# A change to a kernel

A Trainium2 kernel in raw Bass. Each change is traced through the code before it is run; then its result is given, and at the end why.

## The inputs

From the reference program:

~~~python
kernel_name = 'mk_hybrid_d2_jaxref_r8_84f127'
~~~

The reference program's inputs, by name, type and shape:

~~~text
L0_attn_a_x: float32 [2, 1024, 128]
L0_attn_a_x_r: float32 [128]
L0_attn_a_x_w: float32 [128]
L0_attn_a_x_k: float32 [128]
L0_attn_a_x_v: float32 [128]
L0_attn_a_x_a: float32 [128]
L0_attn_a_x_b: float32 [128]
L0_attn_a_x_g: float32 [128]
L0_attn_a_W_r: float32 [128, 128]
L0_attn_a_W_w: float32 [128, 128]
L0_attn_a_W_k: float32 [128, 128]
L0_attn_a_W_v: float32 [128, 128]
L0_attn_a_W_a: float32 [128, 128]
L0_attn_a_W_b: float32 [128, 128]
L0_attn_a_W_g: float32 [128, 128]
L0_attn_a_W_o: float32 [128, 128]
L0_attn_a_b_o: float32 [128]
L0_attn_a_gn_w: float32 [128]
L0_attn_a_gn_b: float32 [128]
L0_attn_b_gamma1: float32 [128]
L0_attn_b_beta1: float32 [128]
L0_attn_b_wq: float32 [128, 16, 8]
L0_attn_b_wk: float32 [128, 16, 8]
L0_attn_b_wv: float32 [128, 16, 8]
L0_attn_b_wo: float32 [16, 8, 128]
L0_attn_b_w1: float32 [128, 512]
L0_attn_b_b1: float32 [512]
L0_attn_b_w2: float32 [512, 128]
L0_attn_b_b2: float32 [128]
L0_ffn_W_router: float32 [128, 4]
L0_ffn_W1: float32 [4, 128, 512]
L0_ffn_b1: float32 [4, 512]
L0_ffn_Wo: float32 [512, 128]
L0_ffn_bo: float32 [128]
L0_ffn_ln_gamma: float32 [128]
L0_ffn_ln_beta: float32 [128]
L1_attn_a_Wq: bfloat16 [1024, 128]
L1_attn_a_bq: bfloat16 [1024]
L1_attn_a_Wk: bfloat16 [1024, 128]
L1_attn_a_bk: bfloat16 [1024]
L1_attn_a_Wv: bfloat16 [1024, 128]
L1_attn_a_bv: bfloat16 [1024]
L1_attn_a_Wo: bfloat16 [128, 1024]
L1_attn_a_bo: bfloat16 [128]
L1_attn_b_in_proj_w: float32 [128, 544]
L1_attn_b_conv_k: float32 [4, 1, 544]
L1_attn_b_conv_b: float32 [544]
L1_attn_b_theta: float32 [1, 1, 32, 8, 1]
L1_attn_b_decay_slopes: float32 [28]
L1_attn_b_anchor_slopes: float32 [4]
L1_attn_b_score_scale: float32 [32]
L1_attn_b_deriv_logits: float32 [3]
L1_attn_b_W_re: float32 [8, 8]
L1_attn_b_W_im: float32 [8, 8]
L1_attn_b_norm_scale: float32 [16]
L1_attn_b_out_proj_w: float32 [256, 128]
L1_ffn_Wq: float32 [128, 2560]
L1_ffn_Wkv: float32 [128, 5120]
L1_ffn_Ws: float32 [128, 40]
L1_ffn_Wd: float32 [128, 40]
L1_ffn_Wo: float32 [64, 640]
~~~

## The kernel

This version passes the check below. Parts that the changes do not touch are left out, as marked.

~~~python
from contextlib import ExitStack, contextmanager
import concourse.bass as bass
import numpy as np
from concourse import mybir
F32 = mybir.dt.float32
BF16 = mybir.dt.bfloat16
ALU = mybir.AluOpType
ACT = mybir.ActivationFunctionType
AX = mybir.AxisListType
P = 128
BATCH = 2
SEQ = 1024
TOKENS = BATCH * SEQ
TILES = TOKENS // P
CHUNK = 512
CHUNKS = TOKENS // CHUNK
class Chain:
    def __init__(self, eng, sem):
        self.eng, self.sem, self.n, self.at = eng, sem, 0, 0
# ... lines 20 to 25 left out
        before = self.n
# ... lines 27 to 31 left out
        self.at = 0
class Core:
    def __init__(self, nc, dram, ctx):
        self.nc, self.dram = nc, dram
        self.in_use = []
        sb = lambda name, shape, dt=F32: ctx.enter_context(nc.sbuf_tensor(name, shape, dt))
        self.x = sb("residual", [P, TILES, P])
        self.xn = sb("normed", [P, TILES, P])
        self.xt = sb("normed_t", [P, TOKENS])
        self.ident = sb("identity", [P, P])
        self.banks = ctx.enter_context(nc.psum_tensor("banks", [P, 8, CHUNK], F32))
        self.ps = [self.banks[:, i, :] for i in range(8)]
    def semaphore(self, ctx, name):
        handle = ctx.enter_context(self.nc.semaphore(name))
        self.in_use.append(handle)
        return handle
# ... lines 48 to 55 left out
    def row(self, ap, tiles=TILES):
        return ap.unsqueeze(1).to_broadcast([P, tiles, ap.shape[-1]])
    def col(self, ap, n=P):
        return ap.unsqueeze(2).to_broadcast([P, ap.shape[1], n])
# ... lines 60 to 82 left out
def act_copy_transposed(core, act, dst, full, empty, turn=0):
# ... lines 84 to 90 left out
        block = core.block(ctx)
# ... lines 92 to 96 left out
def store_stage(core):
    nc = core.nc
    with nc.semaphore("result_out") as stored, nc.Block() as block:
# ... lines 100 to 103 left out
def rwkv_stage(core):
    nc, d = core.nc, core.dram
    H, K = 16, 8
    STEPS = 64
# ... lines 108 to 116 left out
        sb = lambda name, shape, dt=F32: ctx.enter_context(nc.sbuf_tensor(tag + name, shape, dt))
        sem = lambda name: core.semaphore(ctx, tag + name)
        weights = sb("weights", [P, 8, P])
        mix = sb("mix", [P, 7])
        bo, gn = sb("bo", [P, P]), sb("gn", [P, 2])
# ... lines 122 to 139 left out
        square = flat_yr[:, 0:2048].rearrange("p (t c) -> p t c", c=P)
# ... lines 141 to 143 left out
        loads = sem("loads")
        var_ready, rstd_ready, normed = sem("var_ready"), sem("rstd_ready"), sem("normed")
        xt_full, xt_copied = sem("xt_full"), sem("xt_copied")
        mixed_ready, proj_full, proj_ready = sem("mixed_ready"), sem("proj_full"), sem("proj_ready")
# ... lines 148 to 150 left out
        yr_ready, v_full, kv_ready, o_full, o_copied = (sem(n) for n in ("yr_ready", "v_full", "kv_ready", "o_full", "o_copied"))
# ... lines 152 to 156 left out
        dve_step, pool_step = sem("dve_step"), sem("pool_step")
        LOADS = 13
# ... lines 159 to 161 left out
        block = core.block(ctx)
# ... lines 163 to 203 left out
            def output(i, row):
                ins = mm(core.ps[4 + row // K][:, 0:256], pick[:, row % K, :], yr[:, i, :, :, row].rearrange("p s c -> p c s"),
                         start=(row % K == 0), stop=(row % K == K - 1))
                if row % K == K - 1:
                    ins.then_inc(o_full, 1)
# ... lines 209 to 295 left out
            def copy_outputs(q):
                for i, dst in enumerate((o, yc)):
                    act.wait_ge(o_full, q * 2 + i + 5)
                    nc.scalar.copy(dst[:, :, bass.ds(q * BLOCK, BLOCK)], core.ps[4 + i][:, 0:256].rearrange("p (c s) -> p c s", s=BLOCK)).then_inc(o_copied, 1)
# ... lines 300 to 437 left out
def routed_ffn_stage(core, tag):
    nc, d = core.nc, core.dram
    E, I = 4, 512
    IB = I // P
    with ExitStack() as ctx:
        sb = lambda name, shape, dt=F32: ctx.enter_context(nc.sbuf_tensor(tag + name, shape, dt))
        sem = lambda name: core.semaphore(ctx, tag + name)
# ... lines 445 to 447 left out
        wo = sb("wo", [P, IB, P])
        bo, gamma, beta = sb("bo", [P, P]), sb("gamma", [P, P]), sb("beta", [P, P])
        square = sb("square", [P, TILES, P])
# ... lines 451 to 458 left out
        loads = sem("loads")
        var_ready, rstd_ready, normed = sem("var_ready"), sem("rstd_ready"), sem("normed")
        xt_full, xt_copied = sem("xt_full"), sem("xt_copied")
# ... lines 462 to 464 left out
        y_full, y_free = sem("y_full"), sem("y_free")
        dve_step, act_step, pool_step = sem("dve_step"), sem("act_step"), sem("pool_step")
        logits, hot_ps, y_ps = core.ps[2], core.ps[3], core.ps[4]
        block = core.block(ctx)
# ... lines 469 to 534 left out
        def _(dve):
# ... lines 536 to 553 left out
            with step.loop(CHUNKS, 2) as c:
                dve.wait_ge(y_full, c + 1)
                part = y[:, bass.ds(c * 4, 4), :]
# ... lines 557 to 565 left out
def linear_attention_stage(core):
    nc, d = core.nc, core.dram
    H, M, F = 16, 8, 512
    FB = F // P
    STAB = 0.001
    KV = P + H
    tag = "la_"
    with ExitStack() as ctx:
        sb = lambda name, shape, dt=F32: ctx.enter_context(nc.sbuf_tensor(tag + name, shape, dt))
        sem = lambda name: core.semaphore(ctx, tag + name)
        wq, wkv, wo = sb("wq", [P, P]), sb("wkv", [P, 2 * P]), sb("wo", [P, P])
        w1, b1, w2, b2 = sb("w1", [P, F]), sb("b1", [P, FB]), sb("w2", [P, FB, P]), sb("b2", [P, P])
        gamma, beta, head = sb("gamma", [P, P]), sb("beta", [P, P]), sb("head", [P, H])
        square = sb("square", [P, TILES, P])
# ... lines 580 to 585 left out
        recip = sb("recip", [P, TILES, H])
# ... lines 587 to 590 left out
        loads = sem("loads")
        var_ready, rstd_ready, ln_ready = sem("var_ready"), sem("rstd_ready"), sem("ln_ready")
        xt_full, xt_copied = sem("xt_full"), sem("xt_copied")
        q_full, q_ready = sem("q_full"), sem("q_ready")
        kv_full, k_ready, v_ready = sem("kv_full"), sem("k_ready"), sem("v_ready")
# ... lines 596 to 599 left out
        y_full, y_ready, y_read = sem("y_full"), sem("y_ready"), sem("y_read")
        dve_step, out_gelu = sem("dve_step"), sem("out_gelu")
        block = core.block(ctx)
# ... lines 603 to 612 left out
        def _(pe):
# ... lines 614 to 621 left out
            for g in range(TILES // 2):
# ... lines 623 to 625 left out
                for t in range(2):
                    at = (2 * g + t) * P
# ... lines 628 to 638 left out
            for g in range(TILES // 2):
# ... lines 640 to 642 left out
                for t in range(2):
                    at = (2 * g + t) * P
# ... lines 645 to 649 left out
            for g in range(CHUNKS):
                if g >= 2:
                    pe.wait_ge(add_ready, g - 1)
                for t in range(4):
                    at = (4 * g + t) * P
# ... lines 655 to 672 left out
        def _(act):
# ... lines 674 to 689 left out
            for g in range(CHUNKS):
                act.wait_ge(y_ready, g + 1)
                part = y[:, 4 * g:4 * g + 4, :]
                nc.scalar.activation(part, part, ACT.Gelu).then_inc(out_gelu, 1)
        @block.vector
        def _(dve):
# ... lines 696 to 717 left out
            for g in range(TILES // 2):
                dve.wait_ge(att_full, g + 1)
                part = core.ps[2 + g % 2][:, 0:2 * KV].rearrange("p (t n) -> p t n", t=2)
# ... lines 721 to 734 left out
            for g in range(CHUNKS):
                dve.wait_ge(y_full, g + 1)
                part = y[:, 4 * g:4 * g + 4, :]
# ... lines 738 to 740 left out
            for g in range(CHUNKS):
                dve.wait_ge(out_gelu, g + 1)
                part = slice(4 * g, 4 * g + 4)
                step(v.tensor_tensor(core.x[:, part], core.x[:, part], y[:, part], ALU.add))
class HeadPair:
    T = SEQ // P
    SLOTS = 2 * T
    def __init__(self, core, ctx, tag):
        nc = self.nc = core.nc
        self.core = core
        sb = lambda name, shape, dt=F32: ctx.enter_context(nc.sbuf_tensor(tag + name, shape, dt))
        sem = lambda name: core.semaphore(ctx, tag + name)
        self.qz, self.kt = sb("q_z", [P, 2, SEQ]), sb("k_t", [P, SEQ])
        self.v = sb("v", [P, self.T, 2, 65])
        self.v_hi, self.v_lo = sb("v_hi", [P, self.T, 2, 65], BF16), sb("v_lo", [P, self.T, 2, 65], BF16)
        self.negmax = sb("negmax", [P, 2])
        self.p = sb("p", [P, 2, SEQ])
        self.p_hi, self.p_lo = sb("p_hi", [P, 2, SEQ], BF16), sb("p_lo", [P, 2, SEQ], BF16)
        self.recip = sb("recip", [P, 2])
        self.o = sb("o", [P, self.T, 2, 64])
        self.s_full = sem("s_full")
        self.max_ready = sem("max_ready")
        self.exp_done = sem("exp_done")
        self.pt_full = sem("pt_full")
        self.hi_ready = sem("hi_ready")
        self.lo_ready = sem("lo_ready")
        self.v_split = sem("v_split")
        self.v_split_hi = sem("v_split_hi")
        self.av_done = sem("av_done")
        self.o_ready = sem("o_ready")
        self.recip_ready = sem("recip_ready")
    def pe_seed(self, pe):
        pe.sem_inc(self.pt_full, 4)
        pe.sem_inc(self.av_done, 2)
    def act_seed(self, act):
        act.sem_inc(self.exp_done, 2)
    def dve_seed(self, dve):
        dve.sem_inc(self.lo_ready, 2)
        dve.sem_inc(self.o_ready, 2)
    def pe_wait_pair(self, pe, pair, slot0, tile0):
        if pair == 0:
            pe.wait_ge(self.exp_done, slot0 + 2)
        elif pair == 2:
            pe.wait_ge(self.lo_ready, slot0 * 2 + 2)
        elif pair == 3:
            pe.wait_ge(self.o_ready, tile0 + 2)
    def pe(self, pe, slot0, tile0, unit, banks_free=None):
        nc, core = self.nc, self.core
        def scores(i):
            t, h = i // 2, i % 2
            pe.wait_ge(self.exp_done, slot0 + i + 1)
            for half in range(2):
                ins = nc.tensor.matmul(core.ps[2 * h + half], self.qz[:, h, t * P:(t + 1) * P],
                                       self.kt[:, half * CHUNK:(half + 1) * CHUNK], start=True, stop=True)
            ins.then_inc(self.s_full, 1)
        def transpose(i):
            pe.wait_ge(self.exp_done, slot0 + i + 3)
            for g in range(2):
                pe.wait_ge(self.lo_ready, (slot0 + i) * 2 + g + 1)
                for j in range(4):
                    k = 4 * g + j
                    ins = nc.tensor.transpose(core.ps[4 + g][:, j * P:(j + 1) * P], self.p[:, i % 2, k * P:(k + 1) * P],
                                              core.ident[:])
                ins.then_inc(self.pt_full, 1)
        def values(i):
            t, h = i // 2, i % 2
            pe.wait_ge(self.lo_ready, (slot0 + i) * 2 + 4)
            if h == 0:
                pe.wait_ge(self.o_ready, tile0 + t + 1)
            out = core.ps[6 + t % 2][:, h * 65:(h + 1) * 65]
            for k in range(self.T):
                block = slice(k * P, (k + 1) * P)
                for n, (p, v) in enumerate(((self.p_hi, self.v_hi), (self.p_hi, self.v_lo), (self.p_lo, self.v_hi))):
                    ins = nc.tensor.matmul(out, p[:, h, block], v[:, k, h, :], start=(k == 0 and n == 0),
                                           stop=(k == self.T - 1 and n == 2))
            ins.then_inc(self.av_done, 1)
        for i in range(self.SLOTS + 2):
            if i < self.SLOTS:
                scores(i)
            if i == 1 and banks_free:
                pe.wait_ge(*banks_free)
            if 1 <= i <= self.SLOTS:
                transpose(i - 1)
            if i >= 2:
                if i == 2:
                    pe.wait_ge(self.v_split, unit + 1)
                values(i - 2)
    def act(self, act, slot0):
        nc, core = self.nc, self.core
        for i in range(self.SLOTS + 1):
            if i >= 1:
                h = (i - 1) % 2
                act.wait_ge(self.av_done, slot0 + i)
                for g in range(2):
                    act.wait_ge(self.pt_full, (slot0 + i - 1) * 2 + g + 5)
                    nc.scalar.copy(self.p_hi[:, h, g * CHUNK:(g + 1) * CHUNK], core.ps[4 + g]).then_inc(self.hi_ready, 1)
            if i < self.SLOTS:
                h = i % 2
                act.wait_ge(self.max_ready, slot0 + i + 1)
                act.wait_ge(self.pt_full, (slot0 + i) * 2 + 2)
                nc.scalar.activation(self.p[:, h, :], core.banks[:, 2 * h:2 * h + 2, :], ACT.Exp,
                                     bias=self.negmax[:, h:h + 1]).then_inc(self.exp_done, 1)
    def dve(self, dve, slot0, tile0):
        nc, core = self.nc, self.core
        for i in range(self.SLOTS + 2):
            if i < self.SLOTS:
                h = i % 2
                dve.wait_ge(self.s_full, slot0 + i + 1)
                nc.vector.tensor_reduce(self.negmax[:, h:h + 1], core.banks[:, 2 * h:2 * h + 2, :], AX.XY, ALU.max,
                                        negate=True).then_inc(self.max_ready, 1)
            if 1 <= i <= self.SLOTS:
                h = (i - 1) % 2
                for g in range(2):
                    part = slice(g * CHUNK, (g + 1) * CHUNK)
                    dve.wait_ge(self.hi_ready, (slot0 + i - 1) * 2 + g + 1)
                    nc.vector.tensor_tensor(self.p_lo[:, h, part], core.ps[4 + g], self.p_hi[:, h, part],
                                            ALU.subtract).then_inc(self.lo_ready, 1)
            if i >= 3 and i % 2:
                t = (i - 3) // 2
                dve.wait_ge(self.av_done, slot0 + 2 * t + 4)
                o = core.ps[6 + t % 2][:, 0:130].rearrange("p (h c) -> p h c", h=2)
                nc.vector.reciprocal(self.recip[:], o[:, :, 64]).then_inc(self.recip_ready, 1)
                dve.wait_ge(self.recip_ready, tile0 + t + 1)
                nc.vector.tensor_tensor(self.o[:, t], o[:, :, 0:64], core.col(self.recip[:], 64),
                                        ALU.mult).then_inc(self.o_ready, 1)
    def act_split_values(self, act, slot0, ready):
        act.wait_ge(*ready)
        act.wait_ge(self.av_done, slot0 + 2)
        self.nc.scalar.copy(self.v_hi[:], self.v[:]).then_inc(self.v_split_hi, 1)
# ... lines 870 to 1046 stand in the diff
    PAIRS = H // 2
    ED = E * D
    ROWS_OUT = (P, P, ED - 2 * P)
    with ExitStack() as ctx:
        sb = lambda name, shape, dt=F32: ctx.enter_context(nc.sbuf_tensor(tag + name, shape, dt))
        sem = lambda name: core.semaphore(ctx, tag + name)
        w = sb("w", [P, 3, H, ED])
        w_gate = sb("w_gate", [P, 2 * H * E])
        wo = sb("wo", [P, 3, P])
        stat = sb("stat", [P, 4, TILES])
        gate = sb("gate", [P, 2, TILES, H, E])
        mask = sb("mask", [P, 2, TILES, H, E])
        scratch = sb("scratch", [P, 8 * ED])
        square = scratch[:, 0:TILES * P].rearrange("p (t c) -> p t c", c=P)
# ... lines 1061 to 1067 left out
        hp = HeadPair(core, ctx, tag)
        loads = sem("loads")
        var_ready, rstd_ready, normed = sem("var_ready"), sem("rstd_ready"), sem("normed")
        xt_full, xt_copied = sem("xt_full"), sem("xt_copied")
        gates_full, gates_ready = sem("gates_full"), sem("gates_ready")
        proj_full = sem("proj_full")
        product_ready = sem("product_ready")
        tok_ready = sem("tok_ready")
        v_ready = sem("v_ready")
        qk_full, qk_ready = sem("qk_full"), sem("qk_ready")
        zt_full, zt_ready = sem("zt_full"), sem("zt_ready")
        y_full, y_added = sem("y_full"), sem("y_added")
        dve_step, pool_step, z_ready = sem("dve_step"), sem("pool_step"), sem("z_ready")
        GB = 6
        block = core.block(ctx)
        @block.sync
        def _(sp):
            for dst, src in ((w[:].rearrange("p k h n -> p k (h n)"), d["ex_w"].rearrange("k c n -> c k n")), (w_gate[:], d["ex_gate"]),
                             (wo[:, 0:2, :], d["ex_wo"][0:256, :].rearrange("(j p) c -> p j c", p=P)),
                             (wo[0:64, 2, :], d["ex_wo"][256:320, :])):
                sp.dma_start(dst, src).then_inc(loads, 16)
        @block.tensor
        def _(pe):
            pe_transpose_tiles(core, pe, core.xn, (normed, 1), xt_full, (xt_copied, 0))
            pe.wait_ge(xt_copied, CHUNKS)
            pe.wait_ge(loads, 4 * 16)
            for t in range(TILES):
                ins = nc.tensor.matmul(core.ps[2 + t // GB][:, (t % GB) * 80:(t % GB + 1) * 80], core.xt[:, t * P:(t + 1) * P],
# ... lines 1096 to 1099 left out
            with pe.Fori(0, PAIRS) as pair:
                for b in range(BATCH):
                    u = pair * BATCH + b
                    turn = u * hp.T
                    for t in range(hp.T):
                        for kind in range(3):
                            n = t * 3 + kind
                            if n < 4:
                                hp.pe_wait_pair(pe, n, turn * 2, turn)
# ... lines 1109 to 1114 left out
                            ins.then_inc(proj_full, 1)
# ... lines 1116 to 1123 left out
                    pe.wait_ge(qk_ready, u * 4 + 4)
                    hp.pe(pe, turn * 2, turn, u)
            pe.wait_ge(z_ready, 1)
            for t in range(TILES + 1):
# ... lines 1128 to 1133 left out
                if t >= 1:
                    pe.wait_ge(zt_ready, t)
                    if t >= 3:
                        pe.wait_ge(y_added, t - 2)
# ... lines 1138 to 1140 left out
                    ins.then_inc(y_full, 1)
        @block.scalar
        def _(act):
# ... lines 1144 to 1154 left out
            with act.Fori(0, PAIRS) as pair:
                for b in range(BATCH):
                    u = pair * BATCH + b
                    for g in range(4):
                        act.wait_ge(qk_full, u * 4 + g + 1)
                        chunk = slice((g % 2) * CHUNK, (g % 2 + 1) * CHUNK)
                        if g < 2:
                            for h in range(2):
                                rows = slice(64 * h, 64 * h + 64)
# ... lines 1164 to 1166 left out
                        ins.then_inc(qk_ready, 1)
# ... lines 1168 to 1175 left out
        def _(pool):
            g = nc.gpsimd
            step = Chain(pool, pool_step)
            with step.loop(PAIRS, BATCH * (16 * 2 + 3 * hp.T)) as pair:
                for b in range(BATCH):
                    u = pair * BATCH + b
                    for t in range(hp.T):
                        for kind in range(2):
                            i = t * 3 + kind
                            pool.wait_ge(product_ready, u * 24 + i + 5)
                            part = qk_product[:, t % 2, kind]
# ... lines 1187 to 1200 left out
        def _(dve):
# ... lines 1202 to 1214 left out
            for e in range(E - 1):
                rest = E - 1 - e
# ... lines 1217 to 1253 left out
def ssm_stage(core):
    nc, d = core.nc, core.dram
    K, H = 32, 8
    TAPS = 4
    BLOCKS = 2
# ... lines 1259 to 1263 left out
    with ExitStack() as ctx:
        sb = lambda name, shape, dt=F32: ctx.enter_context(nc.sbuf_tensor(tag + name, shape, dt))
        sem = lambda name: core.semaphore(ctx, tag + name)
# ... lines 1267 to 1277 left out
        square = sb("square", [P, TILES, P])
# ... lines 1279 to 1283 left out
        value = [sb(f"value{j}", [P, BATCH, SEQ]) for j in range(BLOCKS)]
# ... lines 1285 to 1291 left out
        loads = sem("loads")
        var_ready, rstd_ready, normed = sem("var_ready"), sem("rstd_ready"), sem("normed")
        xt_full, xt_copied = sem("xt_full"), sem("xt_copied")
# ... lines 1295 to 1302 left out
        dve_step, act_step = sem("dve_step"), sem("act_step")
        banks4 = core.banks[:, 4:8, :].rearrange("p k n -> p (k n)")
        banks0 = core.banks[:, 0:4, :].rearrange("p k n -> p (k n)")
        block = core.block(ctx)
        LOADS = 16
# ... lines 1308 to 1371 left out
        def _(act):
# ... lines 1373 to 1382 left out
            for i, m in enumerate(ORDER):
# ... lines 1384 to 1386 left out
                for c in range(CHUNKS):
                    act.wait_ge(raw_full, i * CHUNKS + c + 1)
                    at = TAPS - 1 + (c % 2) * CHUNK
                    nc.scalar.copy(raw[i % 2][0:n, c // 2, at:at + CHUNK], core.ps[c][0:n, :]).then_inc(raw_ready, 1)
                if i == 0:
                    act.wait_ge(score_ready, 1)
                    nc.scalar.activation(flat(score), flat(score), ACT.Exp).then_inc(weights_ready, 1)
# ... lines 1394 to 1410 left out
        def _(dve):
# ... lines 1412 to 1417 left out
            dve.wait_ge(loads, LOADS * 16)
# ... lines 1419 to 1448 left out
            def convolve(i):
# ... lines 1450 to 1454 left out
                for k in range(1, TAPS):
                    step(v.scalar_tensor_tensor(out=out[:], in0=raw[i % 2][0:n, :, k:k + SEQ], scalar=tap[:, k:k + 1], in1=out[:],
# ... lines 1457 to 1464 left out
            step(v.tensor_tensor(score[:], score[:], weight[:].unsqueeze(1).to_broadcast([K, BATCH, SEQ]), ALU.mult))
# ... lines 1466 to 1470 left out
            for j in range(BLOCKS):
                x = flat(value[j])
# ... lines 1473 to 1490 left out
                for i, wave in enumerate((cos, sin)):
                    for b in range(BATCH):
                        step(v.tensor_tensor_scan(num[j][i][:, b], ones[:], wave[:, b * SEQ:(b + 1) * SEQ], 0.0, ALU.mult, ALU.add))
                dve.sem_inc(num_ready, 1)
            convolve(4)
            dve.wait_ge(squares_used, 2)
            step(v.reciprocal(factor[:], core.ps[0]))
            dve.sem_inc(power_inv, 1)
            for j in range(BLOCKS):
                dve.wait_ge(gates_ready, j + 1)
                dve.wait_ge(mixed_full, j + 1)
                step(v.tensor_tensor(flat(gate[j]), flat(gate[j]), banks4, ALU.mult))
                step(v.tensor_tensor(flat(gate[j]), flat(gate[j]), banks0, ALU.mult))
                dve.sem_inc(mixed_read, 1)
            dve.wait_ge(out_full, 1)
            step(v.tensor_tensor(core.x[:], core.x[:], banks4.rearrange("p (t c) -> p t c", c=P), ALU.add))
def program(nc, dram):
    with ExitStack() as ctx:
        core = Core(nc, dram, ctx)
        load_stage(core)
        rwkv_stage(core)
        routed_ffn_stage(core, "f0_")
        linear_attention_stage(core)
        routed_ffn_stage(core, "f1_")
        attention_stage(core)
        expert_attention_stage(core, "g0_")
        ssm_stage(core)
        expert_attention_stage(core, "g1_")
        store_stage(core)
def kernel(**inputs):
    import numpy as _np
    import concourse.bacc as _bacc
    from concourse import mybir as _mybir
    from concourse.bass_utils import run_bass_kernel_spmd as _run
    nc = _bacc.Bacc("TRN2", target_bir_lowering=False, num_devices=1)
    arrays, dram = {}, {}
    def give(name, a):
        a = _np.ascontiguousarray(a)
        arrays[f"in_{name}"] = a
        dram[name] = nc.dram_tensor(f"in_{name}", a.shape, _mybir.dt.from_np(a.dtype), kind="ExternalInput").ap()
    give("x", inputs["L0_attn_a_x"])
    give("identity", _np.eye(P, dtype=_np.float32))
    for name in ("W_router", "W1", "b1", "Wo", "bo"):
        give(name, inputs["L0_ffn_" + name])
    give("gamma", inputs["L0_ffn_ln_gamma"])
    give("beta", inputs["L0_ffn_ln_beta"])
    def pair_swapped(a):
        return a.reshape((16, 2, 32) + a.shape[1:])[:, ::-1].reshape(a.shape)
    wq, wk, wv = (_np.asarray(inputs["L1_attn_a_W" + n]) for n in "qkv")
    bq, bk = (_np.asarray(inputs["L1_attn_a_b" + n]) for n in "qk")
    give("at_w", _np.stack([a.T for a in (wq, pair_swapped(wq), wk, pair_swapped(wk), wv)]))
    give("at_bias", _np.stack([a.reshape(8, P) for a in (bq, pair_swapped(bq), bk, pair_swapped(bk))]))
    give("at_bv", inputs["L1_attn_a_bv"])
    give("at_wo", _np.asarray(inputs["L1_attn_a_Wo"]).T)
    give("at_bo", inputs["L1_attn_a_bo"])
    freq = (1.0 / _np.float32(10000.0) ** (_np.arange(0, 64, 2, dtype=_np.float32) / _np.float32(64))).astype(_np.float32)
    angle = (freq[:, None] * _np.arange(SEQ, dtype=_np.float32)[None, :]).astype(_np.float32)
    cos = _np.tile(_np.cos(angle), (4, 1)).astype(_np.float32)
    sin = _np.concatenate([-_np.sin(angle), _np.sin(angle)] * 2).astype(_np.float32)
    give("rope", _np.stack([cos / 8, sin / 8, cos, sin]).astype(_np.float32))
    wkv = _np.asarray(inputs["L1_ffn_Wkv"])
    half = wkv.shape[1] // 2
    give("ex_w", _np.stack([_np.asarray(inputs["L1_ffn_Wq"]), wkv[:, :half], wkv[:, half:]]))
    give("ex_gate", _np.concatenate([_np.asarray(inputs["L1_ffn_Ws"]), _np.asarray(inputs["L1_ffn_Wd"])], axis=1))
    give("ex_wo", _np.asarray(inputs["L1_ffn_Wo"]).reshape(64, 5, P).transpose(1, 0, 2).reshape(320, P))
    for name in ("wq", "wk", "wv", "wo"):
# ... lines 1557 to 1564 left out
    give("ss_taps", _np.concatenate([ssm("conv_k").reshape(4, -1).T, ssm("conv_b").reshape(-1, 1)], axis=1))
# ... lines 1566 to 1568 left out
    at = _np.arange(SEQ, dtype=_np.float32)
    give("ss_dist", _np.stack([SEQ - 1 - at] * 28 + [at] * 4))
# ... lines 1571 to 1595 left out
    dram["out"] = nc.dram_tensor("out", (BATCH, SEQ, P), _mybir.dt.float32, kind="ExternalOutput").ap()
    program(nc, dram)
    return _run(nc, [arrays], core_ids=[0]).results[0]["out"]
~~~

## The check

Each version is built for the chip and then run in the instruction-level simulator with its race detector on. The run must end, and the outputs must be finite and agree with the reference within bounds. A version can fail by a data race, a semaphore race, a deadlock, NaN or inf, wrong values, a read of memory that it has not written, or a refusal by the build. The simulator fills memory that was never written with NaN and refuses most reads of bytes that still belong to an earlier tile. The race detector takes semaphore waits and drains, with what follows from them, as order. Queue order serves between TensorE's matmuls and transposes, except in the row-tile case below; on another engine it does not order a compute instruction's write after an earlier compute instruction's read, whatever the distance. It also counts as data races, when nothing orders them, two engines on one PSUM bank and 32-partition quadrant, reads included; two matmuls from different row tiles of one tiling mode into one bank and quadrant; and two Pool instructions in which different Q7 cores both read or both write the same 16 partitions, the cores being counted from each operand's start partition. A wait on an engine's compute instruction covers its earlier compute instructions. Most reads of SBUF or PSUM bytes last written under another tensor's name are refused, padding included.

## Change 1, to the kernel above

~~~diff
--- before.py
+++ after.py
@@ -870,177 +870,345 @@
     def pool_split_values(self, pool, unit):
         pool.wait_ge(self.v_split_hi, unit + 1)
         self.nc.gpsimd.tensor_tensor(self.v_lo[:], self.v[:], self.v_hi[:], ALU.subtract).then_inc(self.v_split, 1)
+class HeadStream:
+    T = SEQ // P
+    SLOTS = 2 * T
+    def __init__(self, core, ctx, tag):
+        nc = self.nc = core.nc
+        self.core = core
+        sb = lambda name, shape, dt=F32: ctx.enter_context(nc.sbuf_tensor(tag + name, shape, dt))
+        sem = lambda name: core.semaphore(ctx, tag + name)
+        self.qz, self.kt = sb("q_z", [P, 2, 2, SEQ]), sb("k_t", [P, 2, SEQ])
+        self.v = sb("v", [P, self.T, 2, 65])
+        self.v_hi, self.v_lo = sb("v_hi", [P, 2, self.T, 2, 65], BF16), sb("v_lo", [P, 2, self.T, 2, 65], BF16)
+        self.negmax = sb("negmax", [P, 2])
+        self.p = sb("p", [P, 2, SEQ])
+        self.p_hi, self.p_lo = sb("p_hi", [P, 2, SEQ], BF16), sb("p_lo", [P, 2, SEQ], BF16)
+        self.recip = sb("recip", [P, 2])
+        self.o = sb("o", [P, 2, self.T, 2, 64])
+        self.filled = sem("filled")
+        self.s_full = sem("s_full")
+        self.max_ready = sem("max_ready")
+        self.exp_done = sem("exp_done")
+        self.pt_full = sem("pt_full")
+        self.hi_ready = sem("hi_ready")
+        self.lo_ready = sem("lo_ready")
+        self.av_done = sem("av_done")
+        self.o_ready = sem("o_ready")
+        self.recip_ready = sem("recip_ready")
+        self.v_split_hi = sem("v_split_hi")
+        self.v_split = sem("v_split")
+    def fill(self, pool):
+        g = self.nc.gpsimd
+        for ap, value in ((self.v[:, :, :, 64:65], 1.0), (self.qz[:], 0.0), (self.o[:], 0.0), (self.p[:], 1.0),
+                          (self.p_hi[:], 1.0), (self.p_lo[:], 0.0), (self.v_hi[:, 1, :, :, 0:64], 0.0),
+                          (self.v_hi[:, 1, :, :, 64:65], 1.0), (self.v_lo[:, 1], 0.0)):
+            g.memset(ap, value).then_inc(self.filled, 1)
+    FILLS = 9
+    def pe_seed(self, pe):
+        pe.wait_ge(self.filled, self.FILLS)
+        pe.sem_inc(self.pt_full, 2)
+        pe.sem_inc(self.av_done, 1)
+    def act_seed(self, act):
+        act.wait_ge(self.filled, self.FILLS)
+        act.sem_inc(self.exp_done, 2)
+    def dve_seed(self, dve):
+        dve.wait_ge(self.filled, self.FILLS)
+        dve.sem_inc(self.lo_ready, 2)
+        dve.sem_inc(self.o_ready, 1)
+    def scores(self, pe, unit, b, i):
+        s, t, h = unit * self.SLOTS + i, i // 2, i % 2
+        pe.wait_ge(self.exp_done, s + 1)
+        for half in range(2):
+            ins = self.nc.tensor.matmul(self.core.ps[2 * h + half], self.qz[:, b, h, t * P:(t + 1) * P],
+                                        self.kt[:, b, half * CHUNK:(half + 1) * CHUNK], start=True, stop=True)
+        ins.then_inc(self.s_full, 1)
+    def transpose(self, pe, unit, i, g):
+        s, h = unit * self.SLOTS + i, (i - 1) % 2
+        if g == 0:
+            pe.wait_ge(self.exp_done, s + 2)
+        pe.wait_ge(self.lo_ready, s * 2 + g + 1)
+        for j in range(4):
+            k = 4 * g + j
+            ins = self.nc.tensor.transpose(self.core.ps[4 + g][:, j * P:(j + 1) * P], self.p[:, h, k * P:(k + 1) * P],
+                                           self.core.ident[:])
+        ins.then_inc(self.pt_full, 1)
+    def values(self, pe, unit, b, i):
+        s, t, h = unit * self.SLOTS + i, (i - 2) // 2, i % 2
+        own = b if i >= 2 else 1 - b
+        pe.wait_ge(self.lo_ready, s * 2 + 2)
+        if h == 0:
+            pe.wait_ge(self.o_ready, unit * self.T + i // 2 + 1)
+        if i == 2:
+            pe.wait_ge(self.v_split, unit + 1)
+        at = (t % 2) * 130 + h * 65
+        for k in range(self.T):
+            block = slice(k * P, (k + 1) * P)
+            for n, (p, v) in enumerate(((self.p_hi, self.v_hi), (self.p_hi, self.v_lo), (self.p_lo, self.v_hi))):
+                ins = self.nc.tensor.matmul(self.core.ps[6][:, at:at + 65], p[:, h, block], v[:, own, k, h, :],
+                                            start=(k == 0 and n == 0), stop=(k == self.T - 1 and n == 2))
+        ins.then_inc(self.av_done, 1)
+    def act_hi(self, act, unit, i):
+        s, h = unit * self.SLOTS + i, (i - 1) % 2
+        act.wait_ge(self.av_done, s + 1)
+        for g in range(2):
+            act.wait_ge(self.pt_full, s * 2 + g + 3)
+            self.nc.scalar.copy(self.p_hi[:, h, g * CHUNK:(g + 1) * CHUNK], self.core.ps[4 + g]).then_inc(self.hi_ready, 1)
+    def act_exp(self, act, unit, i):
+        s, h = unit * self.SLOTS + i, i % 2
+        act.wait_ge(self.max_ready, s + 1)
+        act.wait_ge(self.pt_full, s * 2 + 2)
+        self.nc.scalar.activation(self.p[:, h, :], self.core.banks[:, 2 * h:2 * h + 2, :], ACT.Exp,
+                                  bias=self.negmax[:, h:h + 1]).then_inc(self.exp_done, 1)
+    def dve_max(self, dve, unit, i):
+        h = i % 2
+        dve.wait_ge(self.s_full, unit * self.SLOTS + i + 1)
+        self.nc.vector.tensor_reduce(self.negmax[:, h:h + 1], self.core.banks[:, 2 * h:2 * h + 2, :], AX.XY, ALU.max,
+                                     negate=True).then_inc(self.max_ready, 1)
+    def dve_lo(self, dve, unit, i):
+        s, h = unit * self.SLOTS + i, (i - 1) % 2
+        for g in range(2):
+            part = slice(g * CHUNK, (g + 1) * CHUNK)
+            dve.wait_ge(self.hi_ready, s * 2 + g + 1)
+            self.nc.vector.tensor_tensor(self.p_lo[:, h, part], self.core.ps[4 + g], self.p_hi[:, h, part],
+                                         ALU.subtract).then_inc(self.lo_ready, 1)
+    def dve_normalise(self, dve, unit, b, i):
+        t = (i - 3) // 2
+        own = b if i >= 3 else 1 - b
+        dve.wait_ge(self.av_done, unit * self.SLOTS + i + 2)
+        o = self.core.ps[6][:, (t % 2) * 130:(t % 2 + 1) * 130].rearrange("p (h c) -> p h c", h=2)
+        self.nc.vector.reciprocal(self.recip[:], o[:, :, 64]).then_inc(self.recip_ready, 1)
+        dve.wait_ge(self.recip_ready, unit * self.T + t + 2)
+        self.nc.vector.tensor_tensor(self.o[:, own, t % self.T], o[:, :, 0:64], self.core.col(self.recip[:], 64),
+                                     ALU.mult).then_inc(self.o_ready, 1)
+    def act_split_values(self, act, unit, b, ready):
+        act.wait_ge(*ready)
+        self.nc.scalar.copy(self.v_hi[:, b], self.v[:]).then_inc(self.v_split_hi, 1)
+    def pool_split_values(self, pool, unit, b):
+        pool.wait_ge(self.v_split_hi, unit + 1)
+        self.nc.gpsimd.tensor_tensor(self.v_lo[:, b], self.v[:], self.v_hi[:, b], ALU.subtract).then_inc(self.v_split, 1)
 def attention_stage(core):
     nc, d = core.nc, core.dram
     PAIRS = 8
+    UNITS = PAIRS * BATCH
     tag = "at_"
     with ExitStack() as ctx:
         sb = lambda name, shape, dt=F32: ctx.enter_context(nc.sbuf_tensor(tag + name, shape, dt))
         sem = lambda name: core.semaphore(ctx, tag + name)
-        w_all = sb("w_all", [P, 5, PAIRS * P], BF16)
-        bias_all = sb("bias_all", [P, 4, PAIRS], BF16)
-        bv_all = sb("bv_all", [P, PAIRS * P], BF16)
+        w = sb("w", [P, 5, (PAIRS + 1) * P], BF16)
+        bias_all, bias = sb("bias_all", [P, PAIRS + 1, 4], BF16), sb("bias", [P, 4])
+        bv = sb("bv", [P, (PAIRS + 1) * P], BF16)
         wo_all = sb("wo_all", [P, PAIRS, P], BF16)
-        bo16 = sb("bo16", [P, P], BF16)
+        wo = sb("wo", [P, PAIRS + 1, P])
+        bo = sb("bo", [P, P], BF16)
         rope = sb("rope", [P, 4, SEQ])
-        w = sb("w", [P, 5, P])
-        bias, bv = sb("bias", [P, 4]), sb("bv", [P, P])
-        wo = sb("wo", [P, PAIRS + 1, P])
+        xt_parts = sb("xt_parts", [P, 3, TOKENS], BF16)
         turned = sb("turned", [P, 2, CHUNK])
         o_t = sb("o_t", [P, SEQ])
         stat = sb("stat", [P, 4, TILES])
         square = sb("square", [P, TILES, P])
-        pair_heads = HeadPair(core, ctx, tag)
-        hp = pair_heads
-        loads = sem("loads")
+        rest = square[:].rearrange("p t c -> p (t c)")
+        hs = HeadStream(core, ctx, tag)
+        loads, padded = sem("loads"), sem("padded")
         var_ready, rstd_ready, normed = sem("var_ready"), sem("rstd_ready"), sem("normed")
         xt_full, xt_copied = sem("xt_full"), sem("xt_copied")
-        w_ready, w_free = sem("w_ready"), sem("w_free")
+        part_ready, rest_ready = sem("part_ready"), sem("rest_ready")
         proj_full = sem("proj_full")
         terms_ready = sem("terms_ready")
+        bias_ready = sem("bias_ready")
         qk_ready = sem("qk_ready")
         v_full, v_ready = sem("v_full"), sem("v_ready")
         ot_full, ot_ready = sem("ot_full"), sem("ot_ready")
         y_full, y_added = sem("y_full"), sem("y_added")
-        dve_step, pool_step = sem("dve_step"), sem("pool_step")
+        dve_step = sem("dve_step")
+        spare = core.ps[7]
+        LOADS = 9
         block = core.block(ctx)
         @block.sync
         def _(sp):
-            for dst, src in ((w_all[:], d["at_w"].rearrange("k c n -> c k n")), (bias_all[:], d["at_bias"].rearrange("k g p -> p k g")),
-                             (bv_all[:], d["at_bv"].partition_broadcast(P)), (wo_all[:], d["at_wo"].rearrange("(g p) c -> p g c", p=P)),
-                             (bo16[:], d["at_bo"].partition_broadcast(P)), (rope[:], d["rope"].rearrange("k p s -> p k s"))):
+            biases = tuple((bias_all[:, 0:PAIRS, k], d["at_bias"][k].rearrange("g p -> p g")) for k in range(4))
+            for dst, src in ((w[:, :, 0:PAIRS * P], d["at_w"].rearrange("k c n -> c k n")),
+                             (bv[:, 0:PAIRS * P], d["at_bv"].partition_broadcast(P)), (wo_all[:], d["at_wo"].rearrange("(g p) c -> p g c", p=P)),
+                             (bo[:], d["at_bo"].partition_broadcast(P)), (rope[:], d["rope"].rearrange("k p s -> p k s"))) + biases:
                 with nc.allow_non_contiguous_dma("head-major weights"):
                     sp.dma_start(dst, src).then_inc(loads, 16)
         @block.tensor
         def _(pe):
             pe_transpose_tiles(core, pe, core.xn, (normed, 1), xt_full, (xt_copied, 0))
-            pe.wait_ge(xt_copied, CHUNKS)
-            hp.pe_seed(pe)
-            def output(u, turn, at):
-                for g in range(2):
-                    pe.wait_ge(hp.o_ready, turn + 2)
+            pe.wait_ge(loads, LOADS * 16)
+            pe.wait_ge(padded, 5)
+            pe.wait_ge(part_ready, 2)
+            pe.wait_ge(rest_ready, 2)
+            def project(unit, pair, b, n, first=False):
+                if n == 0:
+                    if not first:
+                        pe.wait_ge(v_ready, unit * 2)
+                        pe.wait_ge(y_added, unit * 2 - 1)
+                elif n <= 8:
+                    pe.wait_ge(terms_ready, unit * 8 + n)
+                else:
+                    pe.wait_ge(v_ready, unit * 2 + 1)
+                if n < 8:
+                    kind, at = 2 * (n // 4) + n % 2, b * SEQ + (n // 2 % 2) * CHUNK
+                    for j in range(3):
+                        ins = nc.tensor.matmul(spare, w[:, kind, bass.ds(pair * P, P)], xt_parts[:, j, at:at + CHUNK],
+                                               start=(j == 0), stop=(j == 2))
+                    ins.then_inc(proj_full, 1)
+                else:
                     for t in range(4):
-                        ins = nc.tensor.transpose(core.ps[2 * g + 1][:, t * P:(t + 1) * P],
-                                                  hp.o[:, 4 * g + t].rearrange("p h c -> p (h c)"), core.ident[:])
-                    ins.then_inc(ot_full, 1)
-                for g in range(2):
-                    if not isinstance(at, int):
-                        pe.wait_ge(terms_ready, u * 4 + g + 3)
-                    pe.wait_ge(ot_ready, u * 2 + g + 1)
-                    for t in range(4):
-                        ins = nc.tensor.matmul(core.ps[2 * g + 5][:, t * P:(t + 1) * P],
-                                               o_t[:, (4 * g + t) * P:(4 * g + t + 1) * P],
+                        at = b * SEQ + (4 * (n - 8) + t) * P
+                        for j in range(3):
+                            ins = nc.tensor.matmul(spare[:, t * P:(t + 1) * P], xt_parts[:, j, at:at + P],
+                                                   w[:, 4, bass.ds(pair * P, P)], start=(j == 0), stop=(j == 2))
+                    ins.then_inc(v_full, 1)
+            def output(unit, b, at, n, v_count):
+                if n == 0:
+                    pe.wait_ge(v_ready, v_count)
+                    pe.wait_ge(hs.o_ready, unit * hs.T + 2)
+                else:
+                    pe.wait_ge(ot_ready, unit * 2 + min(n, 2))
+                if n == 3:
+                    pe.wait_ge(y_added, unit * 2 + 2)
+                for t in range(4):
+                    tile = 4 * (n % 2) + t
+                    if n < 2:
+                        ins = nc.tensor.transpose(spare[:, t * P:(t + 1) * P], hs.o[:, 1 - b, tile].rearrange("p h c -> p (h c)"),
+                                                  core.ident[:])
+                    else:
+                        ins = nc.tensor.matmul(spare[:, t * P:(t + 1) * P], o_t[:, tile * P:(tile + 1) * P],
                                                wo[:, bass.ds(at, 1), :].rearrange("p a b -> p (a b)"), start=True, stop=True)
-                    ins.then_inc(y_full, 1)
+                ins.then_inc(ot_full if n < 2 else y_full, 1)
+            for n in range(10):
+                project(0, 0, 0, n, True)
+            hs.pe_seed(pe)
             with pe.Fori(0, PAIRS) as pair:
-                pe.wait_ge(w_ready, pair + 1)
                 for b in range(BATCH):
                     u = pair * BATCH + b
-                    turn = u * hp.T
-                    for g in range(4):
-                        hp.pe_wait_pair(pe, g, turn * 2, turn)
-                        for twin in range(2):
-                            ins = nc.tensor.matmul(core.ps[2 * g + twin], w[:, 2 * (g // 2) + twin, :],
-                                                   core.xt[:, b * SEQ + (g % 2) * CHUNK:b * SEQ + (g % 2 + 1) * CHUNK],
-                                                   start=True, stop=True)
-                        ins.then_inc(proj_full, 1)
-                    for g in range(2):
-                        pe.wait_ge(terms_ready, u * 4 + g + 1)
-                        for t in range(4):
-                            at = b * SEQ + (4 * g + t) * P
-                            ins = nc.tensor.matmul(core.ps[2 * g][:, t * P:(t + 1) * P], core.xt[:, at:at + P], w[:, 4, :],
-                                                   start=True, stop=True)
-                        ins.then_inc(v_full, 1)
-                    output(u, turn, pair + b)
-                    pe.wait_ge(qk_ready, u * 4 + 5)
-                    pe.wait_ge(v_ready, u * 2 + 2)
-                    hp.pe(pe, turn * 2, turn, u, (y_added, u * 2 + 2))
-            output(PAIRS * BATCH, PAIRS * BATCH * hp.T, PAIRS)
+                    for i in range(hs.SLOTS):
+                        if i == 0:
+                            pe.wait_ge(qk_ready, u * 4 + 5)
+                        hs.scores(pe, u, b, i)
+                        for g in range(2):
+                            hs.transpose(pe, u, i, g)
+                        hs.values(pe, u, b, i)
+                        if i < 10:
+                            project(u + 1, pair + b, 1 - b, i)
+                        elif i < 14:
+                            output(u, b, pair + b, i - 10, u * 2 + 4)
+            for g in range(2):
+                hs.transpose(pe, UNITS, 0, g)
+            hs.values(pe, UNITS, 0, 0)
+            hs.values(pe, UNITS, 0, 1)
+            for n in range(4):
+                output(UNITS, 0, PAIRS, n, UNITS * 2 + 2)
         @block.scalar
         def _(act):
             act_rstd(core, act, stat, var_ready, rstd_ready, 1)
             act_copy_transposed(core, act, core.xt, xt_full, xt_copied)
-            hp.act_seed(act)
-            def copy_outputs(u):
-                for g in range(2):
-                    act.wait_ge(ot_full, u * 2 + g + 1)
-                    nc.scalar.copy(o_t[:, g * CHUNK:(g + 1) * CHUNK], core.ps[2 * g + 1]).then_inc(ot_ready, 1)
+            act.wait_ge(xt_copied, CHUNKS)
+            nc.scalar.copy(xt_parts[:, 0, :], core.xt[:]).then_inc(part_ready, 1)
+            act.wait_ge(rest_ready, 1)
+            nc.scalar.copy(xt_parts[:, 1, :], rest).then_inc(part_ready, 1)
+            hs.act_seed(act)
+            def copy_outputs(u, n):
+                act.wait_ge(ot_full, u * 2 + n + 1)
+                nc.scalar.copy(o_t[:, n * CHUNK:(n + 1) * CHUNK], spare).then_inc(ot_ready, 1)
+            hs.act_split_values(act, 0, 0, (v_ready, 2))
             with act.Fori(0, PAIRS) as pair:
                 for b in range(BATCH):
                     u = pair * BATCH + b
-                    copy_outputs(u)
-                    hp.act_split_values(act, u * hp.SLOTS, (v_ready, u * 2 + 2))
-                    hp.act(act, u * hp.SLOTS)
-            copy_outputs(PAIRS * BATCH)
+                    for i in range(hs.SLOTS):
+                        hs.act_hi(act, u, i)
+                        hs.act_exp(act, u, i)
+                        if i in (10, 11):
+                            copy_outputs(u, i - 10)
+                        if i == 12:
+                            hs.act_split_values(act, u + 1, 1 - b, (v_ready, u * 2 + 4))
+            hs.act_hi(act, UNITS, 0)
+            for n in range(2):
+                copy_outputs(UNITS, n)
         @block.gpsimd
         def _(pool):
-            v = nc.gpsimd
-            pool.wait_ge(loads, 6 * 16)
-            v.memset(wo[:, 0], 0.0).then_inc(pool_step, 1)
-            v.tensor_copy(wo[:, 1:], wo_all[:]).then_inc(pool_step, 1)
+            g = nc.gpsimd
+            hs.fill(pool)
+            for ap in (w[:, :, PAIRS * P:], bias_all[:, PAIRS, :], bv[:, PAIRS * P:], wo[:, 0]):
+                g.memset(ap, 0.0).then_inc(padded, 1)
+            pool.wait_ge(loads, LOADS * 16)
+            g.tensor_copy(wo[:, 1:], wo_all[:]).then_inc(padded, 1)
+            def sum_keys(unit, b):
+                for c in range(2):
+                    pool.wait_ge(terms_ready, unit * 8 + 2 * c + 6)
+                    g.tensor_tensor(hs.kt[:, b, c * CHUNK:(c + 1) * CHUNK], turned[:, 0, :], turned[:, 1, :],
+                                    ALU.add).then_inc(qk_ready, 1)
+                hs.pool_split_values(pool, unit, b)
+            sum_keys(0, 0)
             with pool.Fori(0, PAIRS) as pair:
-                pool.wait_ge(w_free, pair + 1)
-                for dst, src in ((w[:], w_all[:, :, bass.ds(pair * P, P)]), (bias[:], bias_all[:, :, bass.ds(pair, 1)].rearrange("p a b -> p (a b)")),
-                                 (bv[:], bv_all[:, bass.ds(pair * P, P)])):
-                    v.tensor_copy(dst, src).then_inc(pool_step, 1)
-                pool.wait_ge(pool_step, pair * 3 + 5)
-                pool.sem_inc(w_ready, 1)
                 for b in range(BATCH):
-                    u = pair * BATCH + b
-                    for g in (2, 3):
-                        pool.wait_ge(terms_ready, u * 4 + g + 1)
-                        v.tensor_tensor(hp.kt[:, (g % 2) * CHUNK:(g % 2 + 1) * CHUNK], turned[:, 0, :], turned[:, 1, :],
-                                        ALU.add).then_inc(qk_ready, 1)
-                    hp.pool_split_values(pool, u)
+                    sum_keys(pair * BATCH + b + 1, 1 - b)
         @block.vector
         def _(dve):
             v = nc.vector
             step = Chain(dve, dve_step)
-            step(v.memset(hp.v[:, :, :, 64:65], 1.0))
-            step(v.memset(hp.qz[:], 0.0))
-            step(v.memset(hp.o[:], 0.0))
             step(dve_norm(core, step, core.x, core.xn, square, stat, 1e-5, var_ready, rstd_ready, 1))
             dve.sem_inc(normed, 1)
-            dve.wait_ge(loads, 6 * 16)
-            step(v.tensor_tensor(core.x[:], core.x[:], core.row(bo16[:]), ALU.add))
-            hp.dve_seed(dve)
-            def add_outputs(u, b):
-                for g in range(2):
-                    dve.wait_ge(y_full, u * 2 + g + 1)
-                    at = b * hp.T + 4 * g
-                    v.tensor_tensor(core.x[:, at:at + 4, :], core.x[:, at:at + 4, :],
-                                    core.ps[2 * g + 5].rearrange("p (t c) -> p t c", c=P), ALU.add).then_inc(y_added, 1)
-            dve.sem_inc(w_free, 1)
+            dve.wait_ge(loads, LOADS * 16)
+            step(v.tensor_tensor(core.x[:], core.x[:], core.row(bo[:]), ALU.add))
+            dve.wait_ge(part_ready, 1)
+            v.tensor_tensor(rest, core.xt[:], xt_parts[:, 0, :], ALU.subtract).then_inc(rest_ready, 1)
+            dve.wait_ge(part_ready, 2)
+            v.tensor_tensor(xt_parts[:, 2, :], rest, xt_parts[:, 1, :], ALU.subtract).then_inc(rest_ready, 1)
+            dve.wait_ge(padded, 5)
+            def rotate(unit, pair, b, n, first=False):
+                if n < 8:
+                    g, term = n // 2, n % 2
+                    kind, chunk = 2 * (g // 2) + term, slice((g % 2) * CHUNK, (g % 2 + 1) * CHUNK)
+                    dve.wait_ge(proj_full, unit * 8 + n + 1)
+                    if term == 0:
+                        dve.wait_ge(qk_ready, unit * 4 + g + 1)
+                    if n == 0:
+                        v.tensor_copy(bias[:], bias_all[:, bass.ds(pair, 1), :].rearrange("p a b -> p (a b)")).then_inc(bias_ready, 1)
+                        dve.wait_ge(bias_ready, unit + 1)
+                    v.scalar_tensor_tensor(out=turned[:, term, :], in0=spare, scalar=bias[:, kind:kind + 1],
+                                           in1=rope[:, kind, chunk], op0=ALU.add, op1=ALU.mult).then_inc(terms_ready, 1)
+                    if n in (1, 3):
+                        dve.wait_ge(terms_ready, unit * 8 + n + 1)
+                        for h in range(2):
+                            rows = slice(64 * h, 64 * h + 64)
+                            ins = v.tensor_tensor(hs.qz[rows, b, h, chunk], turned[rows, 0, :], turned[rows, 1, :], ALU.add)
+                        ins.then_inc(qk_ready, 1)
+                    return
+                if n == 8 and not first:
+                    dve.wait_ge(hs.v_split, unit)
+                dve.wait_ge(v_full, unit * 2 + n - 7)
+                v.tensor_tensor(hs.v[:, 4 * (n - 8):4 * (n - 7), :, 0:64], spare.rearrange("p (t h c) -> p t h c", t=4, h=2),
+                                bv[:, bass.ds(pair * P, P)].rearrange("p (h c) -> p h c", h=2).unsqueeze(1).to_broadcast([P, 4, 2, 64]),
+                                ALU.add).then_inc(v_ready, 1)
+            def add_outputs(u, b, n):
+                dve.wait_ge(y_full, u * 2 + n + 1)
+                at = b * hs.T + 4 * n
+                v.tensor_tensor(core.x[:, at:at + 4, :], core.x[:, at:at + 4, :], spare.rearrange("p (t c) -> p t c", c=P),
+                                ALU.add).then_inc(y_added, 1)
             dve.sem_inc(qk_ready, 1)
+            dve.sem_inc(y_added, 1)
+            hs.dve_seed(dve)
+            for n in range(10):
+                rotate(0, 0, 0, n, True)
             with dve.Fori(0, PAIRS) as pair:
-                dve.wait_ge(w_ready, pair + 1)
                 for b in range(BATCH):
                     u = pair * BATCH + b
-                    for g in range(4):
-                        dve.wait_ge(proj_full, u * 4 + g + 1)
-                        dve.wait_ge(qk_ready, u * 4 + g + 1)
-                        qk = 2 * (g // 2)
-                        chunk = slice((g % 2) * CHUNK, (g % 2 + 1) * CHUNK)
-                        v.scalar_tensor_tensor(out=turned[:, 0, :], in0=core.ps[2 * g], scalar=bias[:, qk:qk + 1],
-                                               in1=rope[:, qk, chunk], op0=ALU.add, op1=ALU.mult)
-                        v.scalar_tensor_tensor(out=turned[:, 1, :], in0=core.ps[2 * g + 1], scalar=bias[:, qk + 1:qk + 2],
-                                               in1=rope[:, qk + 1, chunk], op0=ALU.add, op1=ALU.mult).then_inc(terms_ready, 1)
-                        if g < 2:
-                            dve.wait_ge(terms_ready, u * 4 + g + 1)
-                            for h in range(2):
-                                rows = slice(64 * h, 64 * h + 64)
-                                ins = v.tensor_tensor(hp.qz[rows, h, chunk], turned[rows, 0, :], turned[rows, 1, :], ALU.add)
-                            ins.then_inc(qk_ready, 1)
-                    for g in range(2):
-                        dve.wait_ge(v_full, u * 2 + g + 1)
-                        v.tensor_tensor(hp.v[:, 4 * g:4 * g + 4, :, 0:64],
-                                        core.ps[2 * g].rearrange("p (t h c) -> p t h c", t=4, h=2),
-                                        bv[:].rearrange("p (h c) -> p h c", h=2).unsqueeze(1).to_broadcast([P, 4, 2, 64]),
-                                        ALU.add).then_inc(v_ready, 1)
-                    add_outputs(u, 1 - b)
-                    hp.dve(dve, u * hp.SLOTS, u * hp.T)
-                dve.sem_inc(w_free, 1)
-            add_outputs(PAIRS * BATCH, 1)
+                    for i in range(hs.SLOTS):
+                        hs.dve_max(dve, u, i)
+                        hs.dve_lo(dve, u, i)
+                        if i % 2:
+                            hs.dve_normalise(dve, u, b, i)
+                        if i < 10:
+                            rotate(u + 1, pair + b, 1 - b, i)
+                        elif 12 <= i < 14:
+                            add_outputs(u, 1 - b, i - 12)
+            hs.dve_lo(dve, UNITS, 0)
+            hs.dve_normalise(dve, UNITS, 0, 1)
+            for n in range(2):
+                add_outputs(UNITS, 1, n)
 def expert_attention_stage(core, tag):
     nc, d = core.nc, core.dram
     H, E, D, TOP = 8, 5, 64, 3
~~~

### Trace

1. Hunks in order.
- New `HeadStream`: `q_z`, `k_t`, `v_hi`, `v_lo`, `o` gain a batch index; new `filled`; seeds change to pt_full 2, av_done 1, exp_done 2, lo_ready 2, o_ready 1. Both value tiles share `ps[6]`.
- Tensors: `w` and `bv` padded to 9 pairs, `bias_all` [P,9,4], `xt_parts` of three bf16 pieces, `rest` as a view of `square`; `w_ready`/`w_free` removed.
- Sync: nine loads.
- PE: projection and output interleaved in slots 0..13, all through `spare = ps[7]`.
- ACT: splits xt, copies outputs at slots 10 and 11, splits values at 12.
- Pool: fills, padding, `sum_keys`.
- DVE: residual pieces, `rotate`, `add_outputs`.

2. Space in bytes per partition. Core: 3*8192+512 = 25088. Stage: 11520+72+16+2304+2048+4608+256+16384+12288+4096+4096+256+8192 = 66136. HeadStream: 16384+8192+3*4160+8+8192+4096+4096+8+8192 = 61648. The sum is 152872, well below the roughly 208 KiB usable.

3. Initial data. The load tuple has 5+4 = 9 entries, and `LOADS = 9`. `fill` has nine memsets, `FILLS = 9`. `padded` gets four memsets and one copy, 5. Index 8 of w, bias and bv is zeroed by Pool, and indices 0..7 come by DMA. PE waits for loads, padded, part_ready 2 and rest_ready 2. DVE waits for loads and padded before `rotate`. `wo` is covered by padded 5.

4. xt pieces. ACT writes part 0 after `xt_copied` reaches CHUNKS; DVE waits part_ready 1 and writes `rest`; ACT waits rest_ready 1 and writes part 1; DVE waits part_ready 2, which follows its own `rest` write through ACT. The three pieces sum back to fp32 xt nearly exactly. The matmul operands are both bf16, and each group of three uses start at j=0 only. The v projection opens its column groups in one bank one after another, so no open sum loses its bits.

5. Score and exp counts, with s the global slot. `act_exp` brings exp_done to s+3. `scores` waits s+1, so exp s-2 has released its banks and `negmax`. `transpose` at s reads slot s-1 and waits s+2, exactly that exp. pt_full after step s is 2s+4; `act_exp` waits 2s+2, the transposes of step s-1, which read slot s-2 in the same half of p. `act_hi` waits 2s+g+3, this step's group g. lo_ready after `dve_lo` s is 2s+4; the transposes wait 2s+g+1, group g of step s-1. Banks 4 and 5 thus go PE, ACT, DVE, PE with a wait at each handover.

6. p_hi and p_lo reuse. `values` brings av_done to s+2. `act_hi` waits s+1, so step s-1, the reader of slot s-3 in the same half, has finished. DVE's p_lo write follows hi_ready. `values` at s needs slot s-2, produced by `dve_lo` at s-1: it waits 2s+2, equal to 2(s-1)+4.

7. Do DVE and PE meet in `ps[6]`, now that both tiles live there? After `dve_normalise` at odd i, o_ready is 1+8u+(i+1)/2. The next `values`, even i+1, waits 8u+(i+1)/2+1, the same number. At u=0, i=3 gives 3 and i=4 waits 3. Across units, i=15 gives 8u+9 and the next i=0 waits 8(u+1)+1. Normalise waits av_done 16u+i+2, the value after this step's h=1 product. The bank alternates strictly. The same chain orders `recip`: the later reciprocal waits av_done, whose h=0 product waited for the earlier multiply.

8. First trip. At i=0 and 1, t is -1 and offset is 130+65h; own is 1. p_hi is 1, v_hi[1] is 0 with 1 in column 64, v_lo[1] is 0, so the divisor is 1024 and the result 0. It lands in o[1,7]; the recip wait is 8*0-1+2 = 1. Output u=0 multiplies wo[:,0]=0. No NaN appears there.

9. Projection chain. PE at n=1..8 waits terms_ready 8*unit+n, DVE's release of spare. n=9 waits v_ready 2*unit+1. For unit u+1, n=0 waits v_ready 2u+2 and y_added 2u+1; y_added starts at the seed 1 and gains 2 per unit, so at u=0 it is 1 and at u=1 it is 3. Kind and chunk are the same on PE and DVE: n=6 gives kind 2, chunk 1 on both.

10. `turned` and qk_ready. From seed 1, n=1 gives 2, n=3 gives 3, Pool gives 4 and 5. DVE waits 1,2,3,4 at n=0,2,4,6, and the next unit waits 5. Pool waits terms 6 and 8, the second terms. Increments by DVE and Pool alternate under waits. Is the `bias` copy a write after an unordered read? At n=0 the qk_ready wait leads to Pool's sum, which waited for all eight earlier terms, so every reader is done; bias_ready orders the new read.

11. Batch buffers. Unit u+1 writes qz, kt, v_hi and v_lo at 1-b while u uses b. The last old readers on PE at 1-b are scores of u-1 and values at i=0,1 of u. qz and kt writes follow proj_full of the present unit, after those scores. ACT's v_hi write at slot 12 follows v_ready, v_full and PE's slot 8, after values i=1. `hs.v` is rewritten at n=8 after v_split of the previous unit, which follows ACT's read. Values at i=2 wait v_split u+1. PE waits qk_ready 4u+5 before scores.

12. Output in slots 10..13. n=0 waits v_ready 2u+4 and o_ready 8u+2, the last tile of the previous unit. n=1 waits ot_ready 2u+1; n=2 waits 2u+2; n=3 waits y_added 2u+2, after the first addition. o[1-b] is rewritten only after DVE has waited y_full, later on PE than the transposes. Weights at pair+b and batch 1-b name the previous unit: u=1 takes wo[:,1], batch 0.

13. Last trip. For u=15, project uses index 8, inside the padding. The tail has s=256: exp_done is 258 and needs 258; lo_ready is 514 for 513 and 514; act_hi needs av_done 257, which is met. Values then need lo_ready 516 after the final `dve_lo`, met; normalise needs av_done 259, met. v_ready reaches 34. Does the tail output n=0 overwrite spare before `add_outputs(15)` finishes? It waits o_ready 130, the final normalise, later on DVE than that addition; the check lets that wait cover it.

14. Can the interleaving deadlock? In slot i, PE needs only exp and lo of slot i-1, `act_hi` needs the transposes of i, DVE needs scores, hi and values of i, then the projection of i. Slot 12 additions need PE slot 12, whose ACT copies sit in slots 10 and 11. Slot 8's v_split comes from the previous unit's ACT slot 12. No wait points forward in a cycle.

15. Legality. Every new DVE operation has at most one PSUM input, Pool touches SBUF only, two SBUF inputs share a start quadrant, and matmul outputs stay in one bank. Chain's body is left out, but the loop does not lean on it.

16. No fault is found. The riskiest new access is the shared `ps[6]`, closed by `pe.wait_ge(self.o_ready, unit * self.T + i // 2 + 1)`. The forecast is that the version passes.

Verdict before the run: it passes the check (chance of passing: 88 in 100).

### Result

The version passed the check.

## Why change 1 passed

A near version failed with a data race:

~~~text
PsumBankConflict: PSUM bank conflict (core 0): PE WRITE(banks) and the earlier DVE READ(banks) both use PSUM bank 7, partitions 0-31, and nothing orders them: the earlier instruction is DVE instruction #26 and engine PE is only synchronized with DVE instructions through #25.
Prior Instruction I-2895 : DVE TensorTensor wait:S[at_v_full]>=2 out=[dt.float32@at_v_set+520:[[1040, 128], [65, 8], [1, 64]]] in=[dt.float32@banks_set+3584:[[4096, 128], [1, 512]], dt.bfloat16@at_bv_set:[[1152, 128], [0, 4], [1, 128]]] op=AluOpType.add  update:S[at_v_ready]++1
[cut]
~~~

From that version to this one (the hunks that bear on the fault; 7 others are left out):

~~~diff
--- before.py
+++ after.py
@@ -1040,7 +1040,9 @@
             pe.wait_ge(part_ready, 2)
             pe.wait_ge(rest_ready, 2)
-            def project(unit, pair, b, n):
+            def project(unit, pair, b, n, first=False):
                 if n == 0:
-                    pe.wait_ge(y_added, max(unit * 2 - 1, 1) if isinstance(unit, int) else unit * 2 - 1)
+                    if not first:
+                        pe.wait_ge(v_ready, unit * 2)
+                        pe.wait_ge(y_added, unit * 2 - 1)
                 elif n <= 8:
                     pe.wait_ge(terms_ready, unit * 8 + n)
@@ -1078,5 +1080,5 @@
                 ins.then_inc(ot_full if n < 2 else y_full, 1)
             for n in range(10):
-                project(0, 0, 0, n)
+                project(0, 0, 0, n, True)
             hs.pe_seed(pe)
             with pe.Fori(0, PAIRS) as pair:
~~~

The easiest place to break is the first loop trip's handover of bank 7, `spare = core.ps[7]`. Before the loop, `rotate` with n = 9 reads it to write the second half of `hs.v`, taking v_ready from 1 to 2. In trip u = 0, slot 0, `project` with unit 1 and n = 0 overwrites the bank.

Its `y_added` wait is for 1*2-1 = 1, which the seed `dve.sem_inc(y_added, 1)` already meets. The slot's earlier waits give no cover: exp_done 1 and 2, lo_ready 1 and 2, and o_ready 1 are seeds, and qk_ready 5 reaches back only to the eight terms. What holds is `pe.wait_ge(v_ready, unit * 2)`, here 2.

The near version lacked that line. Its message names I-2895, wait `at_v_full` >= 2, output offset 520 = 4*130: the n = 9 add, DVE #26. PE was synchronized through #25, likely the n = 8 add that `project` n = 9 waits for. The PE writer is not printed; it is likely that n = 0 matmul. From u = 1 on, `y_added` 3 and more needs real additions, so only the first trip was open. The rule, two engines on one bank and quadrant need an order, stands in the message and in the Trainium skill's PSUM page.

On a chip. No chip run of this version is shown, and a pass in the simulator leaves that open.

The trace in hindsight. The forecast was right. Step 9 decided it: v_ready 2u+2 and y_added 2u+1 recount correctly, 2 and 1 at u = 0. It named the seed 1 and the value 1 at u = 0, but did not draw from them that the v_ready wait alone carries the first handover. Step 16 named the shared `ps[6]` as riskiest; its o_ready counts hold, but the near run broke on bank 7.

Step 14 is false in "PE needs only exp and lo of slot i-1": PE also waits qk_ready, terms_ready, v_ready, y_added, o_ready, v_split and ot_ready; none of these points forward. The byte total 152872 and the tail counts 258, 514, 257, 516, 259, 34 and 130 recount. Step 15 notes that Chain's body is left out, and the loop does not lean on it. The pass settles the deadlock and space doubts for the checker.

To carry over. When a software-pipelined kernel gives one PSUM bank to several users in turn, name the bank's previous reader on the first loop trip and check whether each wait there is met by a seed; a wait that is sound from the second trip on may order nothing on the first.
